# A change to a kernel

A Trainium2 kernel in raw Bass. Each change is traced through the code before it is run; then its result is given, and at the end why.

## The inputs

The reference program's inputs, by name, type and shape:

~~~text
x: float32 [32, 128, 256]
ctx_1024: float32 [32, 128, 256]
L0_attn_past_kv: float32 [16, 16, 16]
L0_attn_W_qkv: float32 [256, 768]
L0_attn_gn_weight: float32 [16]
L0_attn_gn_bias: float32 [16]
L0_xattn_Wq: float32 [256, 256]
L0_xattn_Wk: float32 [256, 256]
L0_xattn_Wv: float32 [256, 256]
L0_xattn_Wo: float32 [256, 256]
L0_xattn_bo: float32 [256]
L0_ffn_router_w: float32 [8, 256]
L0_ffn_w_fc: float32 [8, 256, 1024]
L0_ffn_b_fc: float32 [8, 1024]
L0_ffn_w_proj: float32 [8, 1024, 256]
L0_ffn_b_proj: float32 [8, 256]
~~~

## The kernel

This version passes the check below. Parts that the changes do not touch are left out, as marked.

~~~python
import concourse.bass as bass
from concourse import mybir
from contextlib import ExitStack
import numpy as np
B, T, C = 32, 128, 256
N_TOK = B * T
NH, HD = 16, 16
E, H = 8, 1024
P = 128
NCH = C // P
TW = 32
NT = P // TW
PAIR = TW // HD
HPT = NCH * PAIR
HC = H // P
SLOT = 256
HALVES = SLOT // P
ROW = C + 2
CAP = N_TOK + SLOT
EPS = 1e-5
SCALE = 1.0 / float(np.sqrt(HD))
CROSS = float(NH * HD)
# ... lines 23 to 30 stand in the diff
    def __init__(self, loop, k):
        self.n = ROUND * loop + k
        self.r = k % ROUND
        self.g = loop + k // ROUND
        self.fixed = isinstance(loop, int)
    def exists(self):
        return not self.fixed or 0 <= self.n < B
class Chain:
    def __init__(self, eng, sem, base):
        self.eng, self.sem, self.base, self.k = eng, sem, base, 0
    def link(self, ins, then=None):
        ins.then_inc(self.sem, 1)
        self.k += 1
        self.eng.wait_ge(self.sem, self.base + self.k)
        if then:
            then(self.eng)
def decoder_kernel(nc, x, ctx_in, kv_blocks, w_qkv, gn_scale, gn_shift, wq_t, wk_t, wv_t, wo_t, bo,
                   router_t, w_fc, b_fc, w_proj, b_proj, decay_c, small_c, bits_c, out):
# ... lines 49 to 51 left out
    ds = bass.ds
    ctx = ExitStack()
    with ctx:
# ... lines 55 to 59 left out
        def sem(name):
            return ctx.enter_context(nc.semaphore(name))
        sent = nc.dram_tensor("sent_rows", [E, CAP, ROW], f32, kind="Internal").ap()
        sent_flat = sent.rearrange("e r c -> (e r) c")
        total = nc.dram_tensor("residual_sum", [N_TOK + SLOT, C], f32, kind="Internal").ap()
        small = sb("small", [P, 2 * P + 32])
        bits = sb("bits", [P, BITS], bf16)
# ... lines 67 to 73 left out
        tab_i = sb("tab_i", [1, 4, E], i32)
# ... lines 75 to 78 left out
        decay = ab("decay", [P, NT, HPT * T])
        ident, stat_w = small[:, 0:P], small[:, P:2 * P]
        eps_c, minus_one, one_c, t_c = (small[:, 2 * P + i:2 * P + i + 1] for i in range(4))
        slot_neg = [small[:, 2 * P + 4 + i:2 * P + 5 + i] for i in range(HPT)]
        region = small[:, 2 * P + 8:2 * P + 16]
        lanes8 = small[:, 2 * P + 16:2 * P + 24]
        lane = small[:, 2 * P + 24:2 * P + 25]
        half_neg = small[:, 2 * P + 25:2 * P + 29]
        own_head = [small[:, 2 * P + 29 + j:2 * P + 30 + j] for j in range(PAIR)]
        pad_row = small_c[:, 2 * P + 32:2 * P + 32 + HALVES * ROW].rearrange("p (h c) -> p h c", h=HALVES)
        before_b, ones_b = bits[:, 0:P], bits[:, P:2 * P]
        rows_t = [bits[:, (2 + b) * P:(3 + b) * P] for b in range(NT)]
        rows_s = [bits[:, (6 + b) * P:(7 + b) * P] for b in range(NT)]
        above, below = bits[:, 10 * P:10 * P + TW], bits[:, 10 * P + TW:10 * P + 2 * TW]
        wqk_s = ab("wqk_s", [P, NCH, 2 * C])
        wvr_s = ab("wvr_s", [P, NCH, C])
        wva_s = ab("wva_s", [P, NCH, C])
        wq_s = ab("wq_s", [P, NCH, C])
        wk_s = ab("wk_s", [P, NCH, C])
        wo_s = ab("wo_s", [P, NCH, C])
        bo_s = ab("bo_s", [P, C])
        rt_s = ab("rt_s", [P, NCH, E])
        kvb = ab("kvb", [P, NCH, P])
        gnw = ab("gnw", [P, C])
        gnb = ab("gnb", [P, C])
# ... lines 104 to 114 left out
        bits_f = staging[:, 0:BITS]
        kvb_raw = staging[:, 3 * 512:3 * 512 + C].rearrange("p (k n) -> p k n", k=NCH)
# ... lines 117 to 167 left out
        h_f = [sb(f"h_f{i}", [P, SLOT]) for i in range(2)]
        h_hi = [sb(f"h_hi{i}", [P, SLOT], f32r) for i in range(4)]
        h_lo = [sb(f"h_lo{i}", [P, SLOT], f32r) for i in range(4)]
        xs_hi = sb("xs_hi", [P, NCH, SLOT], f32r)
        xs_lo = sb("xs_lo", [P, NCH, SLOT], f32r)
        y_b = sb("y_b", [P, HALVES, C])
        y_w = sb("y_w", [P, HALVES, C])
        NLAST = N_TOK // (4 * P)
        last_in = [sb(f"last_in{i}", [P, 4, C]) for i in range(NLAST)]
        last_out = [sb(f"last_out{i}", [P, 4, C]) for i in range(NLAST)]
        last_nm = sb("last_nm", [P, NLAST, 4])
        last_rs = sb("last_rs", [P, NLAST, 4])
        last_st = sb("last_st", [P, NLAST, 4, 6])
        last_mv = sb("last_mv", [P, NLAST, 4, 2])
        last_ve = sb("last_ve", [P, NLAST, 4])
        bank = [ctx.enter_context(nc.psum_tensor(f"bank{i}", [P, 512], f32)) for i in range(8)]
        ps_s, (ps_prep, ps_y, bank_g, ps_f) = bank[0:NT], bank[NT:8]
        ps_g = bank_g[:, 0:C]
# ... lines 186 to 192 stand in the diff
            max_scores att_maxed max_T max_out att_scores att_exp att_done o_out o_turned
            rden_done att_norm att_back att_back_out att_proj
            ln2_chain ln2_var ln2_rstd x2_done x2_again x2_T x2_T_out logits lg_out
            top_chain gap_done gap_exp picked ranked rank_read put_chain placed share_chain shared
            tab_chain counts_ready tab_ready raw_split raw_hi w_ready chain_first
            rows_turned rows_in xs_chain xs_ready fc_done h_done h_chain h_split
            y_done y_chain y_biased y_weighted meta_ready last_chain last_var last_rstd_raw last_rstd last_act last_dve out_stored
            passed""".split()
        s = {k: sem(k) for k in names}
# ... lines 202 to 213 stand in the diff
            with eng.Fori(0, E // 2 - 1) as pair:
                for k in range(2):
                    body(2 * pair + k, k, True, True)
            body(E - 2, 0, True, False)
            body(E - 1, 1, False, False)
        def first(c, k):
            return c.fixed and c.n < k
# ... lines 221 to 228 stand in the diff
                for k in range(ROUND):
                    step(loop, k)
            for k in range(B - ROUND, B + DRAIN):
                step(0, k)
        def own_columns(v):
            head = v[:, 0, 0:HD]
            return bass.AP(head.tensor, head.offset,
# ... lines 236 to 247 stand in the diff
            def load(c):
                if not first(c, 4):
                    sp.wait_ge(s["xb_done"], c.n - 3)
                    apart(sp)
                    sp.wait_ge(s["prep_T"], c.n - 3)
                    apart(sp)
                sp.dma_start(x_t[c.r][:, :], x[ds(c.n, 1), :, :].rearrange("b t c -> (b t) c"))\
                    .then_inc(s_load[c.r], 16)
                sp.dma_start(c_t[c.r][:, :], ctx_in[ds(c.n, 1), :, :].rearrange("b t c -> (b t) c"))\
                    .then_inc(s_load[c.r], 16)
            def store_total(c):
                sp.wait_ge(s["x2_done"], c.n + 1)
                apart(sp)
# ... lines 261 to 283 stand in the diff
                             w_fc[ds(e, 1), :, :].rearrange("e (k p) n -> p (e k) n", p=P))\
                    .then_inc(s_wraw, 16)
                sp.dma_start(w_raw[:, NCH * H:WROW].rearrange("p (k n) -> p k n", k=HC),
                             w_proj[ds(e, 1), :, :].rearrange("e (k p) n -> p (e k) n", p=P))\
                    .then_inc(s_wraw, 16)
            def step(loop, k):
                if k >= 0:
                    run(load, At(loop, k + 3))
                run(store_total, At(loop, k - 3))
                if isinstance(loop, int) and k == LEAD - 1:
                    sp.dma_start(bfc_s[:, :, :], b_fc).then_inc(s["consts_expert"], 16)
                    sp.dma_start(bproj_s[:, :, :].rearrange("p e c -> p (e c)"),
                                 b_proj.rearrange("e c -> (e c)").partition_broadcast(P))\
                        .then_inc(s["consts_expert"], 16)
                    load_weights(0)
                if k == SPLIT + HC // SPLITS:
# ... lines 300 to 313 stand in the diff
                    apart(sp)
                    sp.dma_start(rows[:, :, :],
                                 sent[ds(e, 1), ds(j * SLOT, SLOT), :].rearrange("e (h p) c -> p (e h) c", p=P))\
                        .then_inc(s_rows, 16)
                if has_after:
                    sp.wait_ge(s["raw_split"], e + 2)
                    apart(sp)
                    load_weights(e + 2)
            experts(sp, expert)
            n_all = sp.value_load(tab_i[0:1, 3, 0:1], min_val=E, max_val=(2 * N_TOK) // SLOT + E)
            sp.wait_ge(s["rows_turned"], n_all + EVER)
            sp.wait_ge(s["meta_ready"], n_all + EVER)
            sp.dma_start(rows[:, :, :], sent[0, 0:SLOT, :].rearrange("(h p) c -> p h c", p=P)).then_inc(s_rows, 16)
            total_v = total[0:N_TOK, :].rearrange("(b p j) c -> b p j c", p=P, j=4)
            out_v = out.rearrange("b t c -> (b t) c").rearrange("(b p j) c -> b p j c", p=P, j=4)
            n_add = sp.value_load(tab_i[0:1, 3, 1:2], min_val=E, max_val=16 * ((2 * N_TOK) // SLOT + E))
            for half in range(HALVES):
                sp.wait_ge(s_added[half], n_add + 16 * EVER)
                apart(sp)
            for b in range(NLAST):
                sp.dma_start(last_in[b][:, :, :], total_v[b]).then_inc(s_last[b], 16)
            for b in range(NLAST):
                sp.wait_ge(s["last_act"], 3 * (b + 1))
                sp.wait_ge(s["last_dve"], b + 1)
                sp.dma_start(out_v[b], last_out[b][:, :, :]).then_inc(s["out_stored"], 16)
            sp.wait_ge(s["out_stored"], 16 * NLAST)
        @block.tensor
        def _(pe):
            mm, tr = nc.tensor.matmul, nc.tensor.transpose
            def tile(r):
# ... lines 344 to 349 stand in the diff
                    for k in range(NCH):
                        at = (i * NCH + k) * P
                        last = tr(ps_prep[:, at:at + P], src[:, k * P:(k + 1) * P], ident)
# ... lines 353 to 358 stand in the diff
                                  xcT[:, 0, k, :], start=(k == 0), stop=(k == NCH - 1))
# ... lines 360 to 365 stand in the diff
                                  xcT[:, 1, k, :], start=(k == 0), stop=(k == NCH - 1))
# ... lines 367 to 372 stand in the diff
                                  start=(k == 0), stop=(k == NCH - 1))
                last.then_inc(s["prep_v"], 1)
            def ret_scores(c):
                pe.wait_ge(s["qk_out"], c.n + 1)
                for k in range(NCH):
                    at = slice(k * PAIR * T, (k + 1) * PAIR * T)
                    for r in range(NT):
                        if k == 0 and not first(c, 1):
                            if first(c, 2):
                                pe.wait_ge(s["ret_decayed"], r + 1)
                            else:
                                pe.wait_ge(s["att_maxed"], 4 * (c.n - 2) + r + 1)
                        last = mm(ps_s[r][:, at], qkT[tile(r), 1, k, :],
                                  q_own[tile(r), k, :, :].rearrange("p j t -> p (j t)"),
                                  start=(k == 0), stop=(k == NCH - 1))
                        if k == NCH - 1:
                            last.then_inc(s["ret_scores"], 1)
# ... lines 390 to 395 stand in the diff
                    else:
                        pe.wait_ge(s["max_out"], c.n - 1)
                for k in range(NCH):
                    at = slice(k * T, (k + 1) * T)
                    for r in range(NT):
                        mm(ps_y[tile(r), at], kvb[:, k, tile(r)], qkT[:, 0, k, :], start=(k == 0), stop=False)
                    for j in range(PAIR):
                        for r in range(NT):
                            h = (k * NT + r) * PAIR + j
# ... lines 405 to 411 left out
            def y_back(c):
                if not first(c, 1):
                    pe.wait_ge(s["qx_out"], c.n)
                for k in range(NCH):
                    last = tr(ps_g[:, k * P:(k + 1) * P], y_raw[:, k * P:(k + 1) * P], ident)
                last.then_inc(s["y_back"], 1)
            def x1_turn(c):
                pe.wait_ge(s["x1_done"], c.n + 1)
                for k in range(NCH):
                    last = tr(ps_g[:, k * P:(k + 1) * P], x1[:, k * P:(k + 1) * P], ident)
# ... lines 422 to 427 stand in the diff
                                  start=(k == 0), stop=(k == NCH - 1))
                last.then_inc(s["qx"], 1)
            def columns(r, b):
# ... lines 431 to 436 stand in the diff
                        for r in range(NT):
                            if k == 0 and j == 0:
                                if first(c, 1):
                                    pe.wait_ge(s["ret_decayed"], 4 + r + 1)
                                else:
                                    pe.wait_ge(s["att_exp"], 4 * (c.n - 1) + r + 1)
                            mm(ps_s[r][:, at], qx_own[c.r % 2][tile(r), k, j, :], kxT[c.r][tile(r), k, :],
                               start=(k == 0 and j == 0), stop=False)
                for b in range(NT):
# ... lines 446 to 451 left out
            def max_turn(c):
                pe.wait_ge(s["att_maxed"], 4 * (c.n + 1))
                if first(c, 1):
# ... lines 455 to 458 left out
            def att_scores(c):
                for k in range(NCH):
                    at = slice(k * PAIR * T, (k + 1) * PAIR * T)
                    for r in range(NT):
                        if k == 0 and (not c.fixed or c.n + 2 < B):
# ... lines 464 to 475 left out
            def att_values(c):
                pe.wait_ge(s["att_exp"], 4 * (c.n + 1))
                if not c.fixed or c.n + 2 < B:
# ... lines 479 to 486 left out
            def o_turn(c):
                pe.wait_ge(s["o_out"], c.n + 1)
                if not first(c, 1):
# ... lines 490 to 499 left out
            def att_proj(c):
                pe.wait_ge(s["att_back_out"], c.n + 1)
                for k in range(NCH):
                    last = mm(ps_f[:, 0:C], attT[:, k, :], wo_s[:, k, :], start=(k == 0), stop=(k == NCH - 1))
                last.then_inc(s["att_proj"], 1)
            def x2_turn(c):
                pe.wait_ge(s["x2_done"], c.n + 1)
                if not first(c, 1):
# ... lines 508 to 511 left out
            def logits(c):
                pe.wait_ge(s["x2_T_out"], c.n + 1)
                for k in range(NCH):
                    last = mm(ps_f[:, 0:E], x2T[:, k, :], rt_s[:, k, :], start=(k == 0), stop=(k == NCH - 1))
                last.then_inc(s["logits"], 1)
            def rank(c):
                pe.wait_ge(s["picked"], c.n + 1)
                if not c.fixed or c.n + 1 < B:
# ... lines 520 to 522 left out
            def step(loop, k):
# ... lines 524 to 530 left out
                run(ret_values, At(loop, k))
                run(prep_turn, At(loop, k + 1))
                run(rank, At(loop, k - 4))
                run(x2_turn, At(loop, k - 3))
                run(gn_mean, At(loop, k))
                run(y_back, At(loop, k))
                run(max_scores, At(loop, k - 1))
                run(att_values, At(loop, k - 2))
                run(logits, At(loop, k - 3))
                run(prep_qk, At(loop, k + 1))
# ... lines 541 to 552 stand in the diff
                    for half in range(HALVES):
                        last = tr(ps_xs[:, k * SLOT + half * P:k * SLOT + (half + 1) * P],
                                  rows[:, half, k * P:(k + 1) * P], ident)
                last.then_inc(s["rows_turned"], 1)
            pe.wait_ge(s["chain_first"], 1)
            pe.sem_inc(s["rows_turned"], EVER)
            turn_rows(0)
            def expert(e, par, has_next, has_after):
                n_slots = pe.value_load(tab_i[0:1, 0, ds(e, 1)], min_val=1, max_val=N_TOK // SLOT)
                before = pe.value_load(tab_i[0:1, 1, ds(e, 1)], min_val=0, max_val=(2 * N_TOK) // SLOT + E)
                pe.wait_ge(s["w_ready"], HC * (e + 1))
                apart(pe)
                whi, wlo = w_hi[par], w_lo[par]
                def fc(g, j):
# ... lines 567 to 571 left out
                    for k in range(NCH):
                        at = k * H + j * P
                        for w, v in ((whi, xs_hi), (whi, xs_lo), (wlo, xs_hi)):
                            last = mm(ps_h[j % 4][:, 0:SLOT], w[:, at:at + P], v[:, k, :],
# ... lines 576 to 590 left out
                    for j in range(HC + 3):
                        if j < HC:
                            fc(g, j)
                        if j >= 3:
                            if j == 3:
                                pe.wait_ge(s["y_biased"], HALVES * g + EVER)
                            proj(g, j - 3)
                        if j == 5:
                            turn_rows(g + 1)
            experts(pe, expert)
# ... lines 601 to 606 stand in the diff
                    .then_inc(s["prep_T_out"], 1)
            def qk_out(c):
                act.wait_ge(s["prep_qk"], c.n + 1)
                A(qkT[:, :, :, :].rearrange("p a k t -> p (a k t)"), ps_prep[:, :], ACT.Copy)
                for j in range(PAIR):
                    last = A(q_own[:, :, j, :], ps_prep[:, 0:C].rearrange("p (k t) -> p k t", k=NCH), ACT.Copy,
                             scale=own_head[j])
                last.then_inc(s["qk_out"], 1)
            def kx_out(c):
                act.wait_ge(s["prep_kx"], c.n + 1)
                A(kxT[c.r][:, :, :].rearrange("p k t -> p (k t)"), ps_prep[:, 0:C], ACT.Copy)\
                    .then_inc(s["kx_out"], 1)
            def v_out(c):
                act.wait_ge(s["prep_v"], c.n + 1)
                A(own_columns(v_ret), ps_prep[:, 0:C].rearrange("p (g j d) -> p g j d", j=PAIR, d=HD), ACT.Copy)
                A(v_att[c.r][:, :, 0:HD], ps_prep[:, C:2 * C].rearrange("p (h d) -> p h d", d=HD), ACT.Copy)\
                    .then_inc(s["v_out"], 1)
            def y_out(c):
                act.wait_ge(s["ret_done"], c.n + 1)
                A(y_raw[:, :], ps_y[:, 0:C], ACT.Copy, accum_out=y_sums[:, 0:1])
                A(y_sq[:, :], ps_y[:, 0:C], ACT.Square, accum_out=y_sums[:, 1:2]).then_inc(s["y_sums"], 1)
            def x1_T_out(c):
                act.wait_ge(s["x1_T"], c.n + 1)
                A(x1T[:, :, :].rearrange("p k t -> p (k t)"), ps_g, ACT.Copy).then_inc(s["x1_T_out"], 1)
            def qx_out(c):
                act.wait_ge(s["qx"], c.n + 1)
                for j in range(PAIR):
                    last = A(qx_own[c.r % 2][:, :, j, :], ps_g.rearrange("p (k t) -> p k t", k=NCH), ACT.Copy,
                             scale=own_head[j])
                last.then_inc(s["qx_out"], 1)
            def max_out(c):
                act.wait_ge(s["max_T"], c.n + 1)
                for i in range(HPT):
                    last = A(max_rows[:, i, :], ps_y[:, 0:T], ACT.Copy, scale=slot_neg[i])
                last.then_inc(s["max_out"], 1)
            def att_exp(c, r):
                act.wait_ge(s["att_scores"], 4 * c.n + r + 1)
                A(att_p[:, r, :], ps_s[r][:, :], ACT.Exp, scale=SCALE).then_inc(s["att_exp"], 1)
            def o_out(c):
                act.wait_ge(s["att_done"], c.n + 1)
                A(att_o[:, :, :].rearrange("p i t -> p (i t)"), ps_y[:, :], ACT.Copy).then_inc(s["o_out"], 1)
            def att_back_out(c):
                act.wait_ge(s["att_back"], c.n + 1)
                A(attT[:, :, :].rearrange("p k t -> p (k t)"), ps_f[:, 0:C], ACT.Copy)\
                    .then_inc(s["att_back_out"], 1)
            def x2_T_out(c):
                act.wait_ge(s["x2_T"], c.n + 1)
                A(x2T[:, :, :].rearrange("p k t -> p (k t)"), ps_f[:, 0:C], ACT.Copy).then_inc(s["x2_T_out"], 1)
            def x2_again(c):
                act.wait_ge(s["x2_done"], c.n + 1)
                A(x2_row[c.r][1][:, 0:C], x2_row[c.r][0][:, 0:C], ACT.Copy).then_inc(s["x2_again"], 1)
            def gap_exp(c):
                act.wait_ge(s["gap_done"], c.n + 1)
                if not first(c, 1):
                    act.wait_ge(s["shared"], c.n)
                A(gap_e[:, :], gap[:, :], ACT.Exp).then_inc(s["gap_exp"], 1)
            PIECE = WROW // HC
            def split_hi(e, par, j):
# ... lines 665 to 667 left out
                A(w_hi[par][:, at], w_raw[:, at], ACT.Copy).then_inc(s["raw_hi"], 1)
            def step(loop, k):
# ... lines 670 to 673 left out
                for r in range(2):
                    run(att_exp, At(loop, k - 2), r)
                run(y_out, At(loop, k))
                for r in range(2, NT):
                    run(att_exp, At(loop, k - 2), r)
                run(x2_T_out, At(loop, k - 3))
                run(prep_T_out, At(loop, k + 1))
                run(x2_again, At(loop, k - 3))
                run(gap_exp, At(loop, k - 4))
                run(o_out, At(loop, k - 2))
# ... lines 684 to 701 stand in the diff
            def xs_high(g):
                act.wait_ge(s["rows_turned"], g + 1 + EVER)
                apart(act)
                A(xs_hi[:, :, :].rearrange("p k t -> p (k t)"), ps_xs[:, :], ACT.Copy).then_inc(s["xs_chain"], 1)
            xs_high(0)
            def expert(e, par, has_next, has_after):
                n_slots = act.value_load(tab_i[0:1, 0, ds(e, 1)], min_val=1, max_val=N_TOK // SLOT)
                before = act.value_load(tab_i[0:1, 1, ds(e, 1)], min_val=0, max_val=(2 * N_TOK) // SLOT + E)
                def slot(g, split):
                    for j in range(HC):
# ... lines 712 to 716 left out
                        apart(act)
                        A(h_f[j % 2][:, :], ps_h[j % 4][:, 0:SLOT], ACT.Gelu_apprx_tanh,
                          bias=bfc_s[:, ds(e, 1), j:j + 1].rearrange("p e j -> p (e j)")
                          if not isinstance(e, int) else bfc_s[:, e, j:j + 1]).then_inc(s["h_done"], 1)
                        if split:
                            split_hi(e + 1, 1 - par, j)
                    xs_high(g + 1)
                slot(before, has_next)
                with act.If(n_slots > 1):
                    with act.Fori(1, n_slots) as i:
                        slot(before + i, False)
            experts(act, expert)
            for b in range(NLAST):
                act.wait_ge(s["last_rstd"], b + 1)
                for j in range(1, 4):
                    A(last_out[b][:, j, :], last_in[b][:, j, :], ACT.Identity, bias=last_nm[:, b, j:j + 1],
                      scale=last_rs[:, b, j:j + 1]).then_inc(s["last_act"], 1)
        @block.vector
        def _(dve):
# ... lines 736 to 741 stand in the diff
                dve.wait_ge(s["max_scores"], 4 * c.n + r + 1)
                V.reduce_max(row_max[:, r, 0:HPT], ps_s[r][:, :].rearrange("p (h s) -> p h s", s=T), AX.X)\
                    .then_inc(s["att_maxed"], 1)
            def gn_moments(c):
                dve.wait_ge(s["gn_mean"], c.n + 1)
                V.tensor_copy(gm[:, :], ps_y[:, C:C + 2]).then_inc(s["gn_moments"], 1)
# ... lines 748 to 753 stand in the diff
                dve.wait_ge(s["gn_rstd"], c.n + 1)
                dve.wait_ge(s["xb_done"], c.n + 1)
                dve.wait_ge(s["y_centred"], c.n + 1)
                ch = Chain(dve, s["ln1_chain"], LN1 * c.n)
                ch.link(V.scalar_tensor_tensor(out=x1_pre[:, :], in0=y_c[:, :], scalar=grstd[:, 0:1],
                                               in1=xb[:, :], op0=ALU.mult, op1=ALU.add))
                V.bn_stats(l1st[:, :], x1_pre[:, :]).then_inc(s["ln1_chain"], 1)
            def ln1_sum(c):
                dve.wait_ge(s["ln1_chain"], LN1 * c.n + 2)
                apart(dve)
# ... lines 764 to 766 left out
            def ln1_norm(c):
                dve.wait_ge(s["ln1_rstd"], c.n + 1)
                if not first(c, 1):
# ... lines 770 to 780 left out
            def ln2_stats(c):
# ... lines 782 to 785 left out
                ch.link(V.bn_stats(l2st[:, :], x2_pre[:, :]), apart)
                ch.link(V.bn_aggr(l2mv[:, :], l2st[:, :]))
                V.tensor_scalar(l2var[:, :], l2mv[:, 1:2], EPS, None, ALU.add).then_inc(s["ln2_var"], 1)
            def ln2_norm(c):
                dve.wait_ge(s["ln2_rstd"], c.n + 1)
                if not first(c, 4):
                    dve.wait_ge(s_sent[c.r], 32 * c.g)
                    dve.wait_ge(s_total[c.r], 16 * c.g)
                V.tensor_scalar(x2_row[c.r][0][:, 0:C], x2_pre[:, :], l2mv[:, 0:1], l2rstd[:, 0:1],
                                ALU.subtract, ALU.mult).then_inc(s["x2_done"], 1)
            def lg_out(c):
                dve.wait_ge(s["logits"], c.n + 1)
                V.tensor_copy(lg[:, :], ps_f[:, 0:E]).then_inc(s["lg_out"], 1)
            def pick(c):
                dve.wait_ge(s["lg_out"], c.n + 1)
# ... lines 801 to 806 stand in the diff
                ch.link(V.tensor_tensor(hot[:, :, :], lanes8.unsqueeze(1).to_broadcast([P, 2, E]),
                                        top_f[:, :].unsqueeze(2).to_broadcast([P, 2, E]), ALU.is_equal))
                V.tensor_tensor(hot_b[:, :], hot[:, 0, :], hot[:, 1, :], ALU.add).then_inc(s["picked"], 1)
            def put(c):
                ch = Chain(dve, s["put_chain"], PUT * c.n)
                dve.wait_ge(s["ranked"], c.n + 1)
                ch.link(V.tensor_tensor(place[:, :], ps_f[:, 0:E], filled[:, :], ALU.add))
                V.tensor_tensor(filled[:, :], ps_f[:, E:2 * E], filled[:, :], ALU.add).then_inc(s["rank_read"], 1)
                ch.link(V.tensor_tensor(place2[:, :, :], hot[:, :, :],
                                        place[:, :].unsqueeze(1).to_broadcast([P, 2, E]), ALU.mult))
# ... lines 817 to 820 left out
            def split_lo(e, par, j):
                at = slice(j * PIECE, (j + 1) * PIECE)
                dve.wait_ge(s["raw_hi"], HC * e + j + 1)
                last = V.tensor_tensor(w_lo[par][:, at], w_raw[:, at], w_hi[par][:, at].bitcast(f32),
# ... lines 825 to 829 left out
            def step(loop, k):
# ... lines 831 to 844 left out
                run(ln1_norm, At(loop, k))
                if SPLIT <= k < SPLIT + HC // SPLITS:
                    for j in range(SPLITS):
                        split_lo(0, 0, SPLITS * (k - SPLIT) + j)
            V.memset(v_ret[:, :, :], 0.0)
            for i in range(4):
                V.memset(v_att[i][:, :, HD:TW], 0.0).then_inc(s["cleared_first"], 1)
            V.memset(row_max[:, :, :], 0.0)
            V.memset(ones_f[:, :], 1.0)
            for i in range(4):
# ... lines 855 to 862 stand in the diff
            steps(dve, step)
            ch = Chain(dve, s["tab_chain"], 0)
            row = tab_f
            V.memset(row[0:1, 3, :], 1.0)
            ch.link(V.tensor_tensor(row[0:1, 2, :], filled[0:1, :], region[0:1, :], ALU.subtract))
            V.tensor_copy(tab_i[0:1, 2, :], row[0:1, 2, :]).then_inc(s["counts_ready"], 1)
            ch.link(V.tensor_scalar(row[0:1, 0, :], row[0:1, 2, :], float(SLOT - 1), None, ALU.add))
            ch.link(V.tensor_copy(tab_i[0:1, 0, :], row[0:1, 0, :]))
            ch.link(V.tensor_scalar(tab_i[0:1, 1, :], tab_i[0:1, 0, :], SLOT.bit_length() - 1, None,
                                    ALU.logical_shift_right))
            ch.link(V.tensor_copy(row[0:1, 0, :], tab_i[0:1, 1, :]))
# ... lines 874 to 879 left out
            ch.link(V.tensor_copy(tab_i[0:1, 0:2, :], row[0:1, 0:2, :]))
            V.tensor_copy(tab_i[0:1, 3, :], row[0:1, 3, :]).then_inc(s["tab_ready"], 1)
            dve.wait_ge(s["tab_ready"], 1)
            dve.sem_inc(s["chain_first"], 1)
            dve.wait_ge(s["consts_expert"], 16 * CONSTS_EXPERT)
# ... lines 885 to 896 left out
            def expert(e, par, has_next, has_after):
                n_slots = dve.value_load(tab_i[0:1, 0, ds(e, 1)], min_val=1, max_val=N_TOK // SLOT)
                before = dve.value_load(tab_i[0:1, 1, ds(e, 1)], min_val=0, max_val=(2 * N_TOK) // SLOT + E)
                def slot(g, split):
                    for j in range(HC):
# ... lines 902 to 908 left out
                        if split:
                            split_lo(e + 1, 1 - par, j)
                    split_rows(g + 1)
                    for half in range(HALVES):
                        dve.wait_ge(s_added[half], 16 * (g + EVER))
                        apart(dve)
# ... lines 915 to 920 left out
                    for half in range(HALVES):
                        bias = bproj_s[:, e, :] if isinstance(e, int) else \
                            bproj_s[:, ds(e, 1), :].rearrange("p e c -> p (e c)")
                        V.tensor_tensor(y_b[:, half, :], ps_out[half][:, 0:C], bias, ALU.add)\
                            .then_inc(s["y_biased"], 1)
                slot(before, has_next)
# ... lines 927 to 954 left out
        def _(pool):
            G = nc.gpsimd
            def xb_(c):
                pool.wait_ge(s_load[c.r], 32 * (c.g + 1))
                if not first(c, 1):
                    pool.wait_ge(s["ln1_chain"], LN1 * (c.n - 1) + 1)
                G.tensor_tensor(xb[:, :], x_t[c.r][:, :], gnb[:, :], ALU.add).then_inc(s["xb_done"], 1)
# ... lines 962 to 969 left out
            def shares(c):
                row1, row2 = x2_row[c.r]
                pool.wait_ge(s["gap_exp"], c.n + 1)
# ... lines 973 to 980 left out
            def rstd(c, out_ap, var_ap, wait, done):
                pool.wait_ge(s[wait], c.n + 1)
                G.tensor_tensor(out_ap, var_ap, half_neg[:, 0:1], ALU.pow).then_inc(s[done], 1)
            def x1_bo_(c):
                pool.wait_ge(s["x1_done"], c.n + 1)
                if not first(c, 4):
                    pool.wait_ge(s["ln2_chain"], LN2 * (c.n - 4) + 1)
                G.tensor_tensor(x1_bo[c.r][:, :], x1[:, :], bo_s[:, :], ALU.add).then_inc(s["x1_bo_done"], 1)
            def send(c):
                pool.wait_ge(s["placed"], c.n + 1)
                apart(pool)
                pool.wait_ge(s["x2_again"], c.n + 1)
                apart(pool)
                for k in range(2):
                    G.indirect_dma_start(sent_flat, bass.IndirectOffsetOnAxis(pos[c.r][:, k:k + 1], 0),
                                         x2_row[c.r][k][:, :], None).then_inc(s_sent[c.r], 16)
            def step(loop, k):
                run(xb_, At(loop, k))
                run(rstd, At(loop, k - 3), l2rstd[:, :], l2var[:, :], "ln2_var", "ln2_rstd")
                run(gn_rstd, At(loop, k))
                run(shares, At(loop, k - 4))
# ... lines 1002 to 1009 stand in the diff
                G.dma_start(total[N_TOK + half * P:N_TOK + (half + 1) * P, :], pad_row[:, half, 0:C])\
                    .then_inc(s_added[half], 16 * EVER)
# ... lines 1012 to 1018 stand in the diff
                before = pool.value_load(tab_i[0:1, 1, ds(e, 1)], min_val=0, max_val=(2 * N_TOK) // SLOT + E)
                with pool.Fori(0, n_slots) as i:
                    g = before + i
                    for half in range(HALVES):
                        pool.wait_ge(s["y_biased"], HALVES * g + half + 1 + EVER)
                        apart(pool)
                        pool.wait_ge(s_added[half], 16 * (g + EVER))
                        apart(pool)
                        G.tensor_scalar(y_w[:, half, :], y_b[:, half, :], meta[:, half, 0:1], None, ALU.mult)\
# ... lines 1028 to 1030 left out
                        apart(pool)
# ... lines 1032 to 1039 left out
def shape_constants():
# ... lines 1041 to 1045 left out
    decay = np.ascontiguousarray(power[order].transpose(1, 0, 2)).astype(np.float32).reshape(P, NT, HPT * T)
    p = np.arange(P)
    small = np.zeros((P, 2 * P + 32 + HALVES * ROW), np.float32)
    small[:, 0:P] = np.eye(P)
    small[:, P:2 * P] = 1.0 / (T * C)
    small[:, 2 * P:2 * P + 4] = EPS, -1.0, 1.0, float(T)
    for i in range(HPT):
        small[:, 2 * P + 4 + i] = np.where(p % TW == i, -1.0, 0.0)
    small[:, 2 * P + 8:2 * P + 16] = np.arange(E) * CAP
    small[:, 2 * P + 16:2 * P + 24] = np.arange(E)
    small[:, 2 * P + 24] = p
    small[:, 2 * P + 25:2 * P + 29] = -0.5
    for j in range(PAIR):
        small[:, 2 * P + 29 + j] = p % TW // HD == j
    for half in range(HALVES):
        small[:, 2 * P + 32 + half * ROW + C + 1] = N_TOK + half * P + p
    bits = np.zeros((P, BITS), np.float32)
    bits[:, 0:P] = p[:, None] < p[None, :]
    bits[:, P:2 * P] = 1.0
    q = p % TW
    for b in range(NT):
        at = slice((2 + b) * P, (3 + b) * P)
        bits[:, at] = (p[None, :] == TW * b + q[:, None]) & (q[:, None] < TW - 1)
        bits[q == TW - 1, at] = p < TW * b
        at = slice((6 + b) * P, (7 + b) * P)
        bits[:, at] = (p[None, :] == TW * b + q[:, None]) & (q[:, None] > 0)
        bits[q == 0, at] = p >= TW * (b + 1)
    c = np.arange(TW)
    at = slice(10 * P, 10 * P + TW)
    bits[:, at] = np.where((c[None, :] > q[:, None]) | (q[:, None] == TW - 1), NEG, 0.0)
    at = slice(10 * P + TW, 10 * P + 2 * TW)
    bits[:, at] = np.where((c[None, :] < q[:, None]) | (q[:, None] == 0), NEG, 0.0)
    return decay, small, bits
def kernel(**inputs):
# ... lines 1080 to 1090 left out
    decay, small, bits = shape_constants()
    data = {
        "x": a["x"], "ctx_in": a["ctx_1024"], "kv_blocks": blocks, "w_qkv": a["L0_attn_W_qkv"],
        "gn_scale": per_channel(a["L0_attn_gn_weight"]), "gn_shift": per_channel(a["L0_attn_gn_bias"]),
        "wq_t": a["L0_xattn_Wq"].T, "wk_t": a["L0_xattn_Wk"].T, "wv_t": a["L0_xattn_Wv"].T,
        "wo_t": wo_rows, "bo": a["L0_xattn_bo"], "router_t": a["L0_ffn_router_w"].T,
# ... lines 1097 to 1099 left out
        "decay_c": decay, "small_c": small, "bits_c": bits,
# ... lines 1101 to 1107 left out
    out = nc.dram_tensor("result", (B, T, C), mybir.dt.float32, kind="ExternalOutput").ap()
# ... lines 1109 to 1111 left out
~~~

## The check

Each version is built for the chip and then run in the instruction-level simulator with its race detector on. The run must end, and the outputs must be finite and agree with the reference within bounds. A version can fail by a data race, a semaphore race, a deadlock, NaN or inf, wrong values, a read of memory that it has not written, or a refusal by the build. The simulator fills memory that was never written with NaN and refuses most reads of bytes that still belong to an earlier tile.

## Change 1, to the kernel above

~~~diff
--- before.py
+++ after.py
@@ -23,8 +23,8 @@
 NEG = -1.0e30
 LEAD = 8
 ROUND = 4
-SPLIT = B + 1
-SPLITS = 4
+SPLIT = B - 4
+SPLITS = 2
 DRAIN = 4
 BITS = 10 * P + 2 * TW
 class At:
@@ -186,7 +186,7 @@
         ps_h = bank[0:4]
         ps_out = bank[4:6]
         ps_xs = bank[6]
-        names = """consts_first consts consts_expert kvb_scaled zeroed cleared_first cleared
+        names = """got_small got_wqk got_wk got_wv got_decay got_mix got_gn got_late consts_expert kvb_scaled bits_out zeroed cleared_first cleared
             prep_T prep_T_out prep_qk qk_out prep_v v_out prep_kx kx_out
             ret_scores ret_decayed ret_done y_sums gn_mean gn_moments gn_chain gn_rstd y_back xb_done y_centred
             ln1_chain ln1_var ln1_rstd x1_done x1_bo_done x1_T x1_T_out qx qx_out
@@ -202,12 +202,12 @@
         s_load = [sem(f"loaded{i}") for i in range(4)]
         s_sent = [sem(f"sent{i}") for i in range(4)]
         s_total = [sem(f"total_stored{i}") for i in range(4)]
-        s_pad = sem("pad_filled")
+        s_pad = [sem(f"pad_filled{par}") for par in range(2)]
         s_wraw = sem("weights_loaded")
         s_rows = sem("rows_loaded")
         s_added = [sem(f"rows_added{half}") for half in range(HALVES)]
         s_last = [sem(f"last_loaded{b}") for b in range(NLAST)]
-        CONSTS_FIRST, CONSTS, CONSTS_EXPERT = 6, 8, 2
+        CONSTS_EXPERT = 2
         EVER = 1
         GN, LN1, LN2, TOP, PUT, SHARE = 3, 3, 3, 4, 4, 3
         def experts(eng, body):
@@ -221,8 +221,10 @@
         def run(stage, c, *more):
             if c.exists():
                 stage(c, *more)
-        def steps(eng, step):
+        def steps(eng, step, between=None):
             step(0, -1)
+            if between:
+                between()
             for k in range(LEAD):
                 step(0, k)
             with eng.Fori(LEAD // ROUND, B // ROUND - 1) as loop:
@@ -236,12 +238,10 @@
                            [list(head.ap[0]), [PAIR * TW, NH // PAIR], [TW + HD, PAIR], [1, HD]])
         def apart(eng):
             eng.sem_inc(s["passed"], 1)
-        def pad_rows(eng, some):
-            eng.wait_ge(s["counts_ready"], 1)
-            for e in some:
-                cnt = eng.value_load(tab_i[0:1, 2, e:e + 1], min_val=0, max_val=N_TOK)
-                eng.dma_start(sent[e, ds(cnt, SLOT), :].rearrange("(h p) c -> p h c", p=P),
-                              pad_row).then_inc(s_pad, 16)
+        def pad_rows(eng, e, par):
+            cnt = eng.value_load(tab_i[0:1, 2, ds(e, 1)], min_val=0, max_val=N_TOK)
+            eng.dma_start(sent[ds(e, 1), ds(cnt, SLOT), :].rearrange("e (h p) c -> p (e h) c", p=P),
+                          pad_row).then_inc(s_pad[par], 16)
         block = ctx.enter_context(nc.Block())
         @block.sync
         def _(sp):
@@ -261,23 +261,12 @@
                 sp.dma_start(total[ds(c.n * T, T), :], x2_row[c.r][0][:, 0:C])\
                     .then_inc(s_total[c.r], 16)
             load(At(0, 0))
-            for dst, src in ((small[:, :], small_c[:, 0:2 * P + 32]),
-                             (wqk_s[:, :, :], w_qkv[:, 0:2 * C].rearrange("(k p) n -> p k n", p=P)),
-                             (wk_s[:, :, :], wk_t.rearrange("(k p) n -> p k n", p=P)),
-                             (wvr_s[:, :, :], w_qkv[:, 2 * C:3 * C].rearrange("(k p) n -> p k n", p=P)),
-                             (wva_s[:, :, :], wv_t.rearrange("(k p) n -> p k n", p=P)),
-                             (decay[:, :, :], decay_c)):
-                sp.dma_start(dst, src).then_inc(s["consts_first"], 16)
+            sp.dma_start(wqk_s[:, :, :], w_qkv[:, 0:2 * C].rearrange("(k p) n -> p k n", p=P))\
+                .then_inc(s["got_wqk"], 16)
+            sp.dma_start(decay[:, :, :], decay_c).then_inc(s["got_decay"], 16)
             load(At(0, 1))
-            for dst, src in ((kvb_raw, kv_blocks.rearrange("k p n -> p k n")),
-                             (gnw[:, :], gn_scale.partition_broadcast(P)),
-                             (gnb[:, :], gn_shift.partition_broadcast(P)),
-                             (bits_f, bits_c),
-                             (wq_s[:, :, :], wq_t.rearrange("(k p) n -> p k n", p=P)),
-                             (wo_s[:, :, :], wo_t.rearrange("(k p) n -> p k n", p=P)),
-                             (bo_s[:, :], bo.partition_broadcast(P)),
-                             (rt_s[:, :, :], router_t.rearrange("(k p) n -> p k n", p=P))):
-                sp.dma_start(dst, src).then_inc(s["consts"], 16)
+            sp.dma_start(bits_f, bits_c).then_inc(s["got_mix"], 16)
+            sp.dma_start(wo_s[:, :, :], wo_t.rearrange("(k p) n -> p k n", p=P)).then_inc(s["got_late"], 16)
             load(At(0, 2))
             def load_weights(e):
                 sp.dma_start(w_raw[:, 0:NCH * H].rearrange("p (k n) -> p k n", k=NCH),
@@ -300,14 +289,18 @@
                     sp.wait_ge(s["raw_split"], 1)
                     load_weights(1)
             steps(sp, step)
-            pad_rows(sp, range(0, E // 2))
-            sp.wait_ge(s_pad, 16 * E)
+            sp.wait_ge(s["counts_ready"], 1)
+            pad_rows(sp, 0, 0)
             for r in range(4):
                 sp.wait_ge(s_sent[r], 32 * (B // 4))
             sp.wait_ge(s["tab_ready"], 1)
             def expert(e, par, has_next, has_after):
                 n_slots = sp.value_load(tab_i[0:1, 0, ds(e, 1)], min_val=1, max_val=N_TOK // SLOT)
                 before = sp.value_load(tab_i[0:1, 1, ds(e, 1)], min_val=0, max_val=(2 * N_TOK) // SLOT + E)
+                if has_next:
+                    pad_rows(sp, e + 1, 1 - par)
+                sp.wait_ge(s_pad[par], 8 * (e - par) + 16)
+                apart(sp)
                 with sp.Fori(0, n_slots) as j:
                     sp.wait_ge(s["rows_turned"], before + j + EVER)
                     sp.wait_ge(s["meta_ready"], before + j + EVER)
@@ -344,6 +337,8 @@
                 return slice(r * TW, (r + 1) * TW)
             def prep_turn(c):
                 pe.wait_ge(s_load[c.r], 32 * (c.g + 1))
+                if first(c, 1):
+                    pe.wait_ge(s["got_small"], 16)
                 if not first(c, 1):
                     pe.wait_ge(s["v_out"], c.n)
                 for i, src in enumerate((x_t[c.r], c_t[c.r])):
@@ -353,6 +348,8 @@
                 last.then_inc(s["prep_T"], 1)
             def prep_qk(c):
                 pe.wait_ge(s["prep_T_out"], c.n + 1)
+                if first(c, 1):
+                    pe.wait_ge(s["got_wqk"], 16)
                 for m in range(2 * NCH):
                     for k in range(NCH):
                         last = mm(ps_prep[:, m * P:(m + 1) * P], wqk_s[:, k, m * P:(m + 1) * P],
@@ -360,6 +357,8 @@
                 last.then_inc(s["prep_qk"], 1)
             def prep_kx(c):
                 pe.wait_ge(s["qk_out"], c.n + 1)
+                if first(c, 1):
+                    pe.wait_ge(s["got_wk"], 16)
                 for m in range(NCH):
                     for k in range(NCH):
                         last = mm(ps_prep[:, m * P:(m + 1) * P], wk_s[:, k, m * P:(m + 1) * P],
@@ -367,6 +366,8 @@
                 last.then_inc(s["prep_kx"], 1)
             def prep_v(c):
                 pe.wait_ge(s["kx_out"], c.n + 1)
+                if first(c, 1):
+                    pe.wait_ge(s["got_wv"], 32)
                 for i, w in enumerate((wvr_s, wva_s)):
                     for k in range(NCH):
                         last = mm(ps_prep[:, i * C:(i + 1) * C], xcT[:, i, k, :], w[:, k, :],
@@ -390,6 +391,8 @@
             def ret_values(c):
                 pe.wait_ge(s["ret_decayed"], 4 * (c.n + 1))
                 pe.wait_ge(s["v_out"], c.n + 1)
+                if first(c, 1):
+                    pe.wait_ge(s["kvb_scaled"], 1)
                 if not first(c, 1):
                     if first(c, 2):
                         pe.wait_ge(s["gn_moments"], 1)
@@ -422,6 +425,8 @@
                 last.then_inc(s["x1_T"], 1)
             def qx(c):
                 pe.wait_ge(s["x1_T_out"], c.n + 1)
+                if first(c, 1):
+                    pe.wait_ge(s["got_late"], 64)
                 for m in range(NCH):
                     for k in range(NCH):
                         last = mm(ps_g[:, m * P:(m + 1) * P], wq_s[:, k, m * P:(m + 1) * P], x1T[:, k, :],
@@ -431,6 +436,8 @@
                 return ps_s[r][:, :].rearrange("p (h s) -> p h s", s=T)[:, :, tile(b)]
             def max_scores(c):
                 pe.wait_ge(s["qx_out"], c.n + 1)
+                if first(c, 1):
+                    pe.wait_ge(s["bits_out"], 1)
                 for k in range(NCH):
                     for j in range(PAIR):
                         at = slice((k * PAIR + j) * T, (k * PAIR + j + 1) * T)
@@ -541,12 +548,10 @@
                 run(max_turn, At(loop, k - 1))
                 run(o_turn, At(loop, k - 2))
                 run(prep_kx, At(loop, k + 1))
-            pe.wait_ge(s["consts_first"], 16 * CONSTS_FIRST)
-            pe.wait_ge(s["kvb_scaled"], 1)
-            pe.wait_ge(s["consts"], 16 * CONSTS)
-            pe.wait_ge(s["zeroed"], 1)
-            pe.wait_ge(s["cleared"], 1)
-            steps(pe, step)
+            def between():
+                pe.wait_ge(s["got_small"], 16)
+                pe.wait_ge(s["cleared"], 1)
+            steps(pe, step, between)
             def turn_rows(g):
                 pe.wait_ge(s_rows, 16 * (g + 1))
                 for k in range(NCH):
@@ -601,6 +606,18 @@
         @block.scalar
         def _(act):
             A = nc.scalar.activation
+            for dst, src, done in (
+                    (small[:, :], small_c[:, 0:2 * P + 32], "got_small"),
+                    (wk_s[:, :, :], wk_t.rearrange("(k p) n -> p k n", p=P), "got_wk"),
+                    (wvr_s[:, :, :], w_qkv[:, 2 * C:3 * C].rearrange("(k p) n -> p k n", p=P), "got_wv"),
+                    (wva_s[:, :, :], wv_t.rearrange("(k p) n -> p k n", p=P), "got_wv"),
+                    (kvb_raw, kv_blocks.rearrange("k p n -> p k n"), "got_mix"),
+                    (gnw[:, :], gn_scale.partition_broadcast(P), "got_gn"),
+                    (gnb[:, :], gn_shift.partition_broadcast(P), "got_gn"),
+                    (wq_s[:, :, :], wq_t.rearrange("(k p) n -> p k n", p=P), "got_late"),
+                    (bo_s[:, :], bo.partition_broadcast(P), "got_late"),
+                    (rt_s[:, :, :], router_t.rearrange("(k p) n -> p k n", p=P), "got_late")):
+                act.dma_start(dst, src).then_inc(s[done], 16)
             def prep_T_out(c):
                 act.wait_ge(s["prep_T"], c.n + 1)
                 A(xcT[:, :, :, :].rearrange("p a k t -> p (a k t)"), ps_prep[:, :], ACT.Copy)\
@@ -684,18 +701,21 @@
                 run(qk_out, At(loop, k + 1))
                 run(max_out, At(loop, k - 1))
                 run(kx_out, At(loop, k + 1))
+                if isinstance(loop, int) and k == 0:
+                    bits_out()
                 if SPLIT <= k < SPLIT + HC // SPLITS:
                     for j in range(SPLITS):
                         split_hi(0, 0, SPLITS * (k - SPLIT) + j)
-            act.wait_ge(s["consts_first"], 16 * CONSTS_FIRST)
-            act.wait_ge(s["consts"], 16 * CONSTS)
-            A(bits[:, :], bits_f, ACT.Copy)
-            A(kvb[:, :, :], kvb_raw, ACT.Copy, scale=CROSS).then_inc(s["kvb_scaled"], 1)
-            act.wait_ge(s["cleared"], 1)
-            steps(act, step)
+            def between():
+                act.wait_ge(s["got_mix"], 32)
+                A(kvb[:, :, :], kvb_raw, ACT.Copy, scale=CROSS).then_inc(s["kvb_scaled"], 1)
+                act.wait_ge(s["cleared"], 1)
+            def bits_out():
+                A(bits[:, :], bits_f, ACT.Copy).then_inc(s["bits_out"], 1)
+            act.wait_ge(s["got_small"], 16)
+            steps(act, step, between)
             act.wait_ge(s["gap_exp"], B)
             A(gelu_warm[:, :], half_neg[:, 0:1], ACT.Gelu_apprx_tanh)
-            pad_rows(act, range(E // 2, E))
             act.wait_ge(s["consts_expert"], 16 * CONSTS_EXPERT)
             act.wait_ge(s["tab_ready"], 1)
             act.sem_inc(s["h_done"], EVER)
@@ -736,6 +756,8 @@
             V = nc.vector
             def ret_decay(c, r):
                 dve.wait_ge(s["ret_scores"], 4 * c.n + r + 1)
+                if r == 0 and first(c, 1):
+                    dve.wait_ge(s["got_decay"], 16)
                 V.tensor_tensor(ret_p[:, r, :], ps_s[r][:, :], decay[:, r, :], ALU.mult)\
                     .then_inc(s["ret_decayed"], 1)
             def att_max(c, r):
@@ -748,6 +770,8 @@
             def gn_centre(c):
                 dve.wait_ge(s["gn_moments"], c.n + 1)
                 dve.wait_ge(s["y_back"], c.n + 1)
+                if first(c, 1):
+                    dve.wait_ge(s["got_gn"], 32)
                 V.scalar_tensor_tensor(out=y_c[:, :], in0=ps_g, scalar=gm[:, 0:1], in1=gnw[:, :],
                                        op0=ALU.subtract, op1=ALU.mult).then_inc(s["y_centred"], 1)
             def ln1_stats(c):
@@ -801,6 +825,8 @@
                 apart(dve)
                 ch = Chain(dve, s["top_chain"], TOP * c.n)
                 ch.link(V.max(top[:, :], lg[:, :]), apart)
+                if not first(c, 1):
+                    dve.wait_ge(s["gap_exp"], c.n)
                 V.tensor_tensor(gap[:, :], top[:, 1:2], top[:, 0:1], ALU.subtract).then_inc(s["gap_done"], 1)
                 ch.link(V.max_index(top_i[:, :], top[:, :], lg[:, :]))
                 ch.link(V.tensor_copy(top_f[:, :], top_i[:, 0:2]))
@@ -855,8 +881,7 @@
                 dve.wait_ge(s["cleared_first"], 4)
                 last = V.memset(v_att[i][:, :, HD:HD + 1], 1.0)
             last.then_inc(s["cleared"], 1)
-            dve.wait_ge(s["consts_first"], 16 * CONSTS_FIRST)
-            dve.wait_ge(s["consts"], 16 * CONSTS)
+            dve.wait_ge(s["got_small"], 16)
             V.tensor_copy(filled[:, :], region)
             V.tensor_copy(tok[:, :], lane).then_inc(s["zeroed"], 1)
             dve.wait_ge(s["zeroed"], 1)
@@ -1002,8 +1027,9 @@
                 run(rstd, At(loop, k), l1rstd[:, :], l1var[:, :], "ln1_var", "ln1_rstd")
                 run(x1_bo_, At(loop, k))
                 run(send, At(loop, k - 4))
-            pool.wait_ge(s["consts_first"], 16 * CONSTS_FIRST)
-            pool.wait_ge(s["consts"], 16 * CONSTS)
+            pool.wait_ge(s["got_gn"], 32)
+            pool.wait_ge(s["got_small"], 16)
+            pool.wait_ge(s["got_late"], 64)
             pool.wait_ge(s["zeroed"], 1)
             steps(pool, step)
             for half in range(HALVES):
@@ -1012,7 +1038,6 @@
             for r in range(4):
                 pool.wait_ge(s_sent[r], 32 * (B // 4))
                 pool.wait_ge(s_total[r], 16 * (B // 4))
-            pool.wait_ge(s_pad, 16 * E)
             pool.wait_ge(s["tab_ready"], 1)
             def expert(e, par, has_next, has_after):
                 n_slots = pool.value_load(tab_i[0:1, 0, ds(e, 1)], min_val=1, max_val=N_TOK // SLOT)
~~~

### Trace

1. The diff in order.
   - Constants: `SPLIT` goes 33→28 and `SPLITS` 4→2.
   - Names: `consts_first` and `consts` become eight `got_*` semaphores plus `bits_out`. `s_pad` becomes a pair.
   - `steps` gains `between`, called after `step(0, -1)`.
   - `pad_rows` handles one expert and takes a parity.
   - SP: four constant loads remain. It pads expert 0, then pads e+1 and waits for pad e inside `expert`.
   - PE: first-tile waits in `prep_turn`, `prep_qk`, `prep_kx`, `prep_v`, `ret_values`, `qx`, `max_scores`.
   - ACT: ten DMAs, `between`, `bits_out` at the end of step 0, no padding.
   - DVE: waits for `got_decay`, `got_gn`, `got_small`, and a new `gap_exp` wait in `pick`.
   - Pool: waits for `got_gn`, `got_small`, `got_late`. Its `s_pad` wait is gone.

2. Semaphore totals. `got_small`, `got_wqk`, `got_wk` and `got_decay` take one DMA each, and are waited at 16. `got_wv` takes wvr and wva: 32. `got_gn` takes gnw and gnb: 32. `got_mix` takes bits_f (SP) and kvb_raw (ACT): 32. `got_late` takes wo (SP) and wq, bo, rt (ACT): 64. Every wait is for the full sum. The Trainium skill's DMA page says a partial count says nothing about which bytes landed; no wait here is partial. Counting the list gives 104 names and 26 array entries, 130 in all.

3. First reads on PE. `ident` is read in `prep_turn(0)` after `got_small`. wqk, wk and wvr/wva follow their own waits in their first stages. kvb is read in `ret_values(0)` after `kvb_scaled`. wq waits at `qx(0)` for 64, which also covers wo in `att_proj` and rt in `logits`, both later in the pipeline on PE. `stat_w` lies in `small`. `bits` is needed by mask products and `rank`; `max_scores(0)` waits `bits_out` in step 1, and rank(0) comes in step 4. All are covered.

4. Is anything in `step(0, -1)` dependent on `cleared`? On PE, tile 0 does `prep_turn`, `prep_qk`, `prep_kx`; on ACT, `prep_T_out`, `qk_out`, `kx_out`. `v_out` writes `v_ret` and `v_att`, which DVE memsets. Its call is in left-out lines 670 to 673, ahead of `prep_T_out(k + 1)` in the step. Were it called with k+1 there, ACT would wait for `prep_v`, which needs `kx_out` of the same tile later on ACT, and the passing code would hang. So it belongs to tile k and first runs in step 0, after `between` waits `cleared`. `own_head` in `qk_out(0)` follows ACT's `got_small` wait.

5. The dropped PE wait for `zeroed` concerned `filled` and `tok`. DVE writes and reads `filled` itself, and Pool still waits `zeroed`. The printed PE lines read neither.

6. Does moving `bits_out` expose `bits_f`? It is `staging[:, 0:1344]`, and kvb_raw starts at 1536. kvb is read in `between`; bits are read after ACT's step 0. If `staging` overlaid `ret_p` of 4×512 columns, `ret_decay(0, r)` would overwrite it in step 0. If it overlaid `att_p`, the first writer is `att_exp(0)` in ACT step 2, after the copy. The declaration is in left-out lines, so this cannot be settled. Within shown lines nothing writes staging before the copy.

7. Deadlock through `bits_out`? ACT reaches it after max_out and kx_out(1) in step 0. kx_out(1) needs `prep_kx(1)`, at the end of PE step 0. PE waits `bits_out` only in step 1. No cycle arises.

8. DVE. decay is guarded at r == 0 of tile 0, and r = 1..3 follow on the same engine. gnw is guarded in `gn_centre(0)`. `region`, `lane` and later `lanes8` follow `got_small`. Pool's gnb, bo and half_neg follow its three waits before `steps`.

9. `pick(c)` now waits `gap_exp >= c.n`, the exp of tile c−1. Can ACT be blocked on DVE's pick(c)? For pick in step K on tile K−3, `logits` needs `x2_T_out(K-3)`, which precedes `gap_exp(K-4)` on ACT. Between them lie `prep_T_out(K+1)`, whose PE turn is before `x2_turn(K-3)`, and `x2_again`, which needs the finished `x2_done`. `gap_exp(K-4)` also needs `gap_done(K-4)` and `shared` of an earlier tile. If pick sits in step c+4 instead, the awaited exp belongs to the previous step. The wait is satisfiable and closes a write after read on `gap`.

10. Split window. HC = 8 and SPLITS = 2, so k = 28, 29, 30, 31 give j = 0..7. `range(B - ROUND, B + DRAIN)` is 28..35, so all four occur there once; LEAD steps 0..7 and dynamic k 0..3 miss it. SP's `k == SPLIT + HC // SPLITS` is 32, waits `raw_split >= 1`, then overwrites `w_raw`. DVE finishes in step 31. Weights 0 were issued at k = 7. What may go wrong is `w_hi[0]` or `w_lo[0]` sharing bytes with a buffer live in steps 28..31; their declarations are left out. The old window, steps 33 and 34, already ran beside attention of tile 31, which suggests separate bytes but does not prove it for retention buffers.

11. Padding. Pad 0 raises `s_pad[0]` to 16, and expert 0 waits 8·0+16 = 16. Expert 0 issues pad 1 on parity 1; expert 1 waits 8·(1−1)+16 = 16. Expert 4 waits 48 after pads 0, 2, 4. Expert 6 waits 64 and issues pad 7, and expert 7 waits 64 after pads 1, 3, 5, 7. Each parity has one pad in flight at its wait, so no other DMA can fill the count. `has_next` is false at e = 7, so no ninth pad occurs.

12. Pad operands. `sent[ds(e,1), ds(cnt,256), :]` becomes [P, 2, ROW], as does `pad_row`; 4096+256 equals CAP. Row 2 of `tab_i` is complete at `counts_ready`, and later copies write rows 0:2 and 3 only. Pads start at cnt, beyond every sent row. The read of `sent[e]` is issued by SP after its own `s_pad[par]` wait, covering the last partial slot.

13. Pool lost its `s_pad` wait. Its expert code takes `meta`, derived from `rows`, whose load SP issues only after the pad wait. The printed Pool lines do not read `sent`. That removal is harmless. ACT no longer pads, and its `tab_i` reads follow `tab_ready`.

14. Weighing. No printed line yields a fault. The riskiest new access is the late read of `bits_f`, with the earlier writes of `w_hi[0]`/`w_lo[0]` second; both depend on hidden overlays. For the late read, `bits_out` is reached after `act.wait_ge(s["got_mix"], 32)` and before the PE wait in `max_scores(0)`. The forecast is that the version passes, with residual risk of a data race from an overlay.

Verdict before the run: it passes the check (chance of passing: 77 in 100).

### Result

The version passed the check.

## Why change 1 passed

A near version failed with a semaphore race:

~~~text
SemaphoreRace: SP (I-342) waits for semaphore $215 pad_filled >= 16, which can be met by SP (I-272) (incremented it to 16) and also by SP (I-338) (incremented it to 32): on hardware the wait may pass after either.
~~~

From that version to this one:

~~~diff
--- before.py
+++ after.py
@@ -203,5 +203,5 @@
         s_sent = [sem(f"sent{i}") for i in range(4)]
         s_total = [sem(f"total_stored{i}") for i in range(4)]
-        s_pad = sem("pad_filled")
+        s_pad = [sem(f"pad_filled{par}") for par in range(2)]
         s_wraw = sem("weights_loaded")
         s_rows = sem("rows_loaded")
@@ -239,8 +239,8 @@
         def apart(eng):
             eng.sem_inc(s["passed"], 1)
-        def pad_rows(eng, e):
+        def pad_rows(eng, e, par):
             cnt = eng.value_load(tab_i[0:1, 2, ds(e, 1)], min_val=0, max_val=N_TOK)
             eng.dma_start(sent[ds(e, 1), ds(cnt, SLOT), :].rearrange("e (h p) c -> p (e h) c", p=P),
-                          pad_row).then_inc(s_pad, 16)
+                          pad_row).then_inc(s_pad[par], 16)
         block = ctx.enter_context(nc.Block())
         @block.sync
@@ -291,5 +291,5 @@
             steps(sp, step)
             sp.wait_ge(s["counts_ready"], 1)
-            pad_rows(sp, 0)
+            pad_rows(sp, 0, 0)
             for r in range(4):
                 sp.wait_ge(s_sent[r], 32 * (B // 4))
@@ -299,6 +299,6 @@
                 before = sp.value_load(tab_i[0:1, 1, ds(e, 1)], min_val=0, max_val=(2 * N_TOK) // SLOT + E)
                 if has_next:
-                    pad_rows(sp, e + 1)
-                sp.wait_ge(s_pad, 16 * (e + 1))
+                    pad_rows(sp, e + 1, 1 - par)
+                sp.wait_ge(s_pad[par], 8 * (e - par) + 16)
                 apart(sp)
                 with sp.Fori(0, n_slots) as j:
~~~

The easiest place to break was the expert padding. In `expert`, SP issues the pad of e+1 before it waits for the pad of e, so two pad DMAs may be in flight. `s_pad` is now a pair: `pad_rows` increments `s_pad[par]`, and the wait is `sp.wait_ge(s_pad[par], 8 * (e - par) + 16)`. Expert 0 needs 16 on parity 0, where only pad 0 has counted; pad 1 counts on parity 1. Expert 6 needs 64 after pads 0, 2, 4, 6, and expert 7 needs 64 after pads 1, 3, 5, 7. Pad e+2 is issued only after the wait for pad e, so no later pad can fill a count.

The near version had one semaphore and `sp.wait_ge(s_pad, 16 * (e + 1))`. Its message says SP (I-342), waiting for `pad_filled >= 16`, can be met by I-272 and also by I-338. The likely pair is pad 0, issued before the experts, and pad 1, issued just before the wait.

The rule is in the message. The Trainium skill's DMA page gives the mechanism: two DMAs in flight on one semaphore can fill the count together before the first has landed. On a chip SP could then load `rows` from unpadded places of `sent` (not run).

The trace in hindsight. Step 11 decided it: it recounts both parities and notes one pad in flight per semaphore.

Step 2 is false in "104 names and 26 array entries, 130 in all": the list holds 103 names, so 129 with the 26. Step 7 is false in "after max_out and kx_out(1) in step 0": `max_out` gets `At(loop, k - 1)`, n = -1, which does not exist, so only `kx_out(1)` runs of those two. Neither alters the finding.

Steps 4, 6, 9, 10 and 13 rested partly on left-out lines: the `v_out` call, the `staging` overlay, where `pick` is called, the bytes of `w_hi`/`w_lo`, and the source of `meta`. The pass settles for the simulator that no overlay in steps 6 and 10 races; it settles nothing about the chip.

To carry over. When a DMA is issued ahead of the wait for an earlier one, check that the two count on different semaphores, unless the wait counts both or the later increment is ordered after the earlier one, then recount each wait's threshold for the first and last trips of each parity.
